# A change to a kernel

A Trainium2 kernel in raw Bass. Each change is traced through the code before it is run; then its result is given, and at the end why.

## The inputs

From the reference program:

~~~python
kernel_name = 'mk_prb_d1_jaxref_r4_2d5e0e'
~~~

The reference program's inputs, by name, type and shape:

~~~text
L0_attn_x: float32 [2, 2048, 512]
L0_attn_Wq: float32 [16, 32, 32]
L0_attn_Wdkv: float32 [16, 128, 32]
L0_attn_Wuk: float32 [16, 128, 32]
L0_attn_Wuv: float32 [16, 128, 32]
L0_attn_ln_g: float32 [16, 128]
L0_attn_ln_b: float32 [16, 128]
L0_attn_Wo_h: float32 [16, 32, 32]
L0_attn_Wo: float32 [512, 512]
L0_attn_bo: float32 [512]
L0_ffn_gate_w: float32 [512, 8]
L0_ffn_gate_b: float32 [8]
L0_ffn_expert_w: float32 [8, 512, 512]
L0_ffn_expert_b: float32 [8, 512]
~~~

## The kernel

This version passes the check below. Parts that the changes do not touch are left out, as marked.

~~~python
import numpy as np
import concourse.bass as bass
from concourse import mybir
from contextlib import ExitStack
def layer_kernel(nc, x, Wq, Wdkv, Wuk, Wuv, ln_g, ln_b, Wo_h, Wo, bo,
                 gate_w, gate_b, expert_w, expert_b, out):
    f32, f16, u32, i32 = mybir.dt.float32, mybir.dt.float16, mybir.dt.uint32, mybir.dt.int32
    ALU, ACT, AX = mybir.AluOpType, mybir.ActivationFunctionType, mybir.AxisListType.X
    ds = bass.ds
    B, S, E = x.shape
    H, L, HD = Wdkv.shape
    NE = gate_w.shape[1]
    P = 128
    KB = E // P
    HK = P // HD
    CH = 512
    CT = CH // P
    NC = S // CH
    ST = S // P
    BH = B * H
# ... lines 21 to 24 left out
    NT = B * ST
# ... lines 26 to 38 left out
    with ctx:
        def sb(name, shape, dt):
            return ctx.enter_context(nc.sbuf_tensor(name, shape, dt))
# ... lines 42 to 45 left out
        w_hi = sb("w_hi", [P, NE, KB * E], f16)
        w_lo = sb("w_lo", [P, NE, KB * E], f16)
        eb_bc = sb("eb_bc", [P, NE, E], f32)
        comb_hl = sb("comb_hl", [P, 2, KB, E], f16)
        bo_bc = sb("bo_bc", [P, E], f32)
# ... lines 51 to 57 stand in the diff
        eps = sb("eps", [P, 1], f32)
        ws_col = sb("ws_col", [P, 1], f32)
        deny = sb("deny", [P, P], f16)
        later = sb("later", [P, P], f16)
        iota = sb("iota", [P, PT], f32)
        chosen = sb("chosen", [P, TOP, NT, NE], f16)
        place = sb("place", [P, TOP, NT], u32)
        place_at = sb("place_at", [P, TOP, NT], u32)
        expert_of = sb("expert_of", [P, PT], i32)
        upper = sb("upper", [P, P], f16)
# ... lines 68 to 72 left out
        x_g0 = sb("x_g0", [P, 2 * E], f16)
        def carve(arena):
            at = [0]
            def take(n, dt=f32):
# ... lines 77 to 79 left out
                assert at[0] <= arena.shape[1], at[0]
                return a if dt == f32 else a.bitcast(dt)
            return take
        t0 = carve(arena1)
        t0(2 * CT * E)
        wdkv = t0(H * HD)
        wuk = t0(H * HD)
        wuv = t0(H * HD)
        wc = t0(H * HD)
# ... lines 89 to 94 stand in the diff
        b_t = t0(H)
        center = t0(P)
        bdo = t0(KB * P).rearrange("p (k c) -> p k c", k=KB)
        wo_raw = t0(4 * E).rearrange("p (n c) -> p n c", n=4)
# ... lines 99 to 106 stand in the diff
        x16 = tA(CT * 2 * E, f16).rearrange("p (t z c) -> p t z c", t=CT, z=2)
        xT = [tA(2 * KB * P, f16).rearrange("p (z k c) -> p z k c", z=2, k=KB) for _ in range(2)]
# ... lines 109 to 122 stand in the diff
        idxf = sb("idxf", [P, CT, 8], f32)
        attn = arena1[:, :].rearrange("p (t g d) -> p t g d", t=ST, g=BH)
        tB = carve(arena2)
        probs = [tB(2 * CH) for _ in range(4)]
        q_st = [tB(S, f16) for _ in range(2)]
        k_st = [tB(S, f16) for _ in range(2)]
        v_sb = [tB(ST * V1).rearrange("p (j f) -> p j f", j=ST) for _ in range(2)]
        ot = [tB(CH) for _ in range(2)]
# ... lines 131 to 150 left out
        xg_T = [tD(2 * KB * P, f16).rearrange("p (z k c) -> p z k c", z=2, k=KB) for _ in range(2)]
        y_sb = [tD(E) for _ in range(2)]
        xc = [tD(E) for _ in range(B)]
        o16 = [tD(2 * E, f16).rearrange("p (z c) -> p z c", z=2) for _ in range(B)]
        oT = [tD(2 * KB * P, f16).rearrange("p (z k c) -> p z k c", z=2, k=KB) for _ in range(B)]
        acc = [tD(E) for _ in range(B)]
        y_g = [[tD(E) for _ in range(TOP)] for _ in range(B)]
        x_g = [x_g0[:, :]] + [y_g[q // 2][q % 2].bitcast(f16) for q in range(1, AHEAD_G)]
        PS = ctx.enter_context(nc.psum_tensor("PS", [P, 8, CH], f32))
# ... lines 160 to 167 stand in the diff
            "counted cnt_ps cnt_done placed dveR id_zero id_done ids_in "
            "cur_done xg_in0 xg_in1 xg_in2 xg_in3 gt_ps gT_done z_ps half_done y_done y_st0 y_st1 "
            "xc_in0 xc_in1 o_hi_done o_lo_done otp_ps oT_done proj_ps yg_in0 yg_in1 gather_at acc_done out_done0 out_done1 dveE dve_z"
        ).split()}
        def linker(engine, semaphore, base=0):
            n = [0]
            def link(ins):
                n[0] += 1
                ins.then_inc(semaphore, 1)
                engine.wait_ge(semaphore, count(base + n[0]))
            return link, n
# ... lines 179 to 181 left out
        def count(n):
            return n + START
        def start(engine, part):
            for semaphore in [s[name] for name in s if name not in FROM_ZERO][part::5]:
                engine.sem_inc(semaphore, START)
# ... lines 187 to 192 left out
        block = ctx.enter_context(nc.Block())
        x_v = x.rearrange("b (g p) d -> b p g d", p=P)
        q_v = q_dram.rearrange("z (b k r) s -> z b r k s", b=B, k=KB)
# ... lines 196 to 202 stand in the diff
        def ahead_tile(i, p, o, more):
            q = p + o
            if q < 0 or (q >= PER_IT and not more):
                return None
            ii = i + q // PER_IT
            q %= PER_IT
            return ii * PER_IT + q, q // CT, q % CT, ii
        def run_tiles(engine, step):
            for p in range(-ROWS_AHEAD, 0):
# ... lines 212 to 217 left out
        QUERIES_AHEAD, TURN_AHEAD, ROWS_AHEAD = 2, 3, 4
# ... lines 219 to 230 left out
        UNITS = head_units()
        NU = len(UNITS)
        LAST = {max(k for k, un in enumerate(UNITS) if un[0] == c): c for c in range(NC)}
        FIRST = {min(k for k, un in enumerate(UNITS) if un[0] == c): c for c in range(NC)}
        PIECES = [(i, p, min(CH, P * (i + 1) - CH * p)) for i in range(ST) for p in range(i // CT + 1)]
        NP_ = len(PIECES)
        PV_LAG = 2
# ... lines 238 to 243 stand in the diff
        ND = len(DIAG)
        def parts(k):
            c, j, (wa, wb), off, _m = UNITS[k]
            return [(0, wa), (1, wb)] if off == CH else [(0, off + wb)]
        EXPS_TO = [sum(len(parts(q)) for q in range(k + 1)) for k in range(NU)]
        NX = EXPS_TO[-1]
        S2_RING, S1_RING = 3, 3
        assert NX % S2_RING == 0
        def exps(it, kk):
            u, k = divmod(kk, NU)
# ... lines 254 to 267 left out
        def _(sp):
            start(sp, 0)
            sp.dma_start(wdkv.rearrange("p (h d) -> p h d", h=H), Wdkv.rearrange("h l d -> l h d")).then_inc(s["w_in"], 16)
            sp.dma_start(wuk.rearrange("p (h d) -> p h d", h=H), Wuk.rearrange("h l d -> l h d")).then_inc(s["w_in"], 16)
            sp.dma_start(wuv.rearrange("p (h d) -> p h d", h=H), Wuv.rearrange("h l d -> l h d")).then_inc(s["w_in"], 16)
            sp.wait_ge(s["zeroed"], count(1))
            for j in range(HK):
                r = slice(HD * j, HD * (j + 1))
                sp.dma_start(bdq[r, :, r], Wq.rearrange("(k j) i o -> j i k o", j=HK)[j]).then_inc(s["wqo_in"], 16)
                sp.dma_start(bdo[r, :, r], Wo_h.rearrange("(k j) e d -> j e k d", j=HK)[j]).then_inc(s["wqo_in"], 16)
# ... lines 278 to 289 stand in the diff
                    sp.wait_ge(s["xn_done"], count(n + 1))
                    sp.dma_start(x_in[u], x_v[u][:, ds((ii + 1) * CT, CT), :]).then_inc(s[f"x_in{u}"], 16)
                at = ahead_tile(i, p, 0, more)
                if at and at[2] % 2:
                    n, u, tl, ii = at
                    h = tl // 2
                    sp.wait_ge(s["kl_done"], count(n + 1))
                    for z, a in enumerate((k_hi, k_lo)):
                        sp.dma_start(k_v[z][u][:, :, ds(ii * CH + h * 2 * P, 2 * P)],
                                     a[:, :, h * 2 * P:(h + 1) * 2 * P]).then_inc(s[f"k_out{h}"], 16)
                    if tl == CT - 1:
                        sp.wait_ge(s["v_done"], count(n + 1))
# ... lines 302 to 304 left out
                if at and at[2] % 2:
                    n, u, tl, ii = at
                    h = tl // 2
                    sp.wait_ge(s["xl_done"], count(n + 1))
                    sp.dma_start(xn_v[u][:, ds(ii * CT + h * 2, 2), :],
                                 x16[:, h * 2:h * 2 + 2].rearrange("p t z c -> p t (z c)")).then_inc(s[f"x_out{h}"], 16)
                at = ahead_tile(i, p, QUERIES_AHEAD, more)
                if at and at[2] % 2:
                    n, u, tl, ii = at
                    h = tl // 2
                    sp.wait_ge(s["ql_done"], count(n + 1))
# ... lines 316 to 319 left out
            wait_stored(sp)
            def load_head(bh, u):
                for st, dram, order in ((q_st[u], q_dram, (0, 0, 1)), (k_st[u], k_dram, (0, 1, 0))):
                    for g, z in enumerate(order):
                        sp.dma_start(st[HD * g:HD * (g + 1), :], dram[z][ds(bh * HD, HD), :]).then_inc(s[f"ld{u}"], 16)
                sp.dma_start(v_sb[u], v_dram[ds(bh, 1), :, :, :].rearrange("o r j f -> (o r) j f")).then_inc(s[f"ld{u}"], 16)
            def max_row(sh, w, c):
                sp.wait_ge(s["mx_done"], count(sh * NC + c + 1))
                sp.sem_inc(s["row_at"], 1)
                for b in range(P // TR):
                    sp.dma_start(q_st[w][3 * HD:3 * HD + 1, c * CH:(c + 1) * CH].rearrange("o (r b i) -> o b r i", r=CT, i=TR)[:, b],
                                 mxT[TR * b:TR * b + CT, c, :]).then_inc(s[f"row_in{c}"], 16)
            def head_moves(sh, u, loads, more):
# ... lines 333 to 343 stand in the diff
                max_row(0, 0, c)
            for u in range(2):
                head_moves(u, u, u > 0, True)
            with sp.Fori(1, BH // 2 - 1) as it:
                for u in range(2):
                    head_moves(it * 2 + u, u, True, True)
            head_moves(BH - 2, 0, True, True)
            head_moves(BH - 1, 1, False, False)
            with sp.Fori(0, PT // 2) as i:
                for u in range(2):
                    sp.wait_ge(s["y_done"], count(i * 2 + u + 1))
                    sp.dma_start(y_dram[ds((i * 2 + u) * P, P), :], y_sb[u]).then_inc(s[f"y_st{u}"], 16)
            def residual(i, u):
                sp.dma_start(xc[u], xc_v[u][ds(i, 1), :, :].rearrange("t p d -> (t p) d")).then_inc(s[f"xc_in{u}"], 16)
            def result(i, u):
                sp.wait_ge(s["acc_done"], count(i * B + u + 1))
                sp.dma_start(out_v[u][ds(i, 1), :, :].rearrange("t p d -> (t p) d"), acc[u]).then_inc(s[f"out_done{u}"], 16)
# ... lines 361 to 368 left out
            for w in range(B):
                sp.wait_ge(s[f"out_done{w}"], count(16 * ST))
        @block.gpsimd
        def _(pool):
            g = nc.gpsimd
            start(pool, 1)
            link, _n = linker(pool, s["pool_link"])
# ... lines 376 to 385 left out
            g.sem_inc(s["zeroed"], 1)
            g.iota(iota[:], [[1, PT]], base=0, channel_multiplier=0, allow_small_or_imprecise_dtypes=True)
            g.iota(token_id[:], [[P, NT]], base=0, channel_multiplier=1)
            link(g.memset(zero_ids[:], 0))
            g.affine_select(out=upper[:], in_=upper[:], compare_op=ALU.is_gt, fill=0.0, base=0,
                            pattern=[[1, P]], channel_multiplier=-1)
            for m in (ident, ident16):
                g.affine_select(out=m[:], in_=m[:], compare_op=ALU.not_equal, fill=1.0, base=0,
                                pattern=[[-1, P]], channel_multiplier=1)
            g.affine_select(out=center, in_=center, compare_op=ALU.not_equal, fill=1.0 - 1.0 / L, base=0,
                            pattern=[[-1, P]], channel_multiplier=1)
            g.affine_select(out=deny[:], in_=deny[:], compare_op=ALU.not_equal, fill=FAR, base=0,
# ... lines 398 to 417 stand in the diff
                    pool.wait_ge(s["rs_done"], count(n + 1))
                    pool.wait_ge(s["tr2_ps"], count(n - 1))
                    g.tensor_tensor(xr[tl % 2].rearrange("p (h d) -> p h d", h=H), xn[:, tl, :].rearrange("p (h d) -> p h d", h=H),
                                    rs[tl % 2][:].unsqueeze(2).to_broadcast([P, H, HD]), ALU.mult).then_inc(s["xr_done"], 1)
            assert CT == KB
# ... lines 423 to 431 left out
            def mask(it, kk):
                c, j, _w, off, _m = UNITS[kk % NU]
                pool.wait_ge(s["exp_done"], count(exps(it, kk)))
                pool.sem_inc(s["mask_at"], 1)
                both = probs[kk % 4][:, 0:2 * off].rearrange("p (a s) -> p a s", a=2)
                wm, step = (2 * P, -P) if (c, j) == (0, 0) else (P, 0)
                g.affine_select(out=both[:, :, 0:wm], in_=both[:, :, 0:wm], compare_op=ALU.is_ge, fill=nought, base=0,
                                pattern=[[step, 2], [1, wm]], channel_multiplier=-1).then_inc(s["mask_done"], 1)
            def add_halves(it, q):
                pool.wait_ge(s["turned_done"], count(it * (2 * NC) + q + 1))
                pool.wait_ge(s["norm_done"], count(it * (2 * NC) + q))
                pool.sem_inc(s["sum_at"], 1)
                g.tensor_tensor(whole, turn2[:, q % 2, :, 0], turn2[:, q % 2, :, 1], ALU.add).then_inc(s["sum_done"], 1)
            def norm(it, q):
                u, c = divmod(q, NC)
                pool.wait_ge(s["rden_done"], count(it * (2 * NC) + q + 1))
# ... lines 448 to 455 stand in the diff
                    if 0 <= hk and (hk < 2 * NU or more) and hk % NU in LAST:
                        add_halves(it, (hk // NU) * NC + LAST[hk % NU])
                    hk = kk - NORM_LAG
                    if 0 <= hk and hk % NU in LAST:
                        norm(it, (hk // NU) * NC + LAST[hk % NU])
                    if ids_from is not None and ids_from + n < TOP * NT:
# ... lines 462 to 465 left out
            assert 2 * len(SPAN) >= TOP * NT
            pool.wait_ge(s["id_done"], 16 * TOP * NT)
            pool.dma_start(ids[:], id_dram.rearrange("(p t) o -> p (t o)", p=P)).then_inc(s["ids_in"], 16)
            with pool.Fori(2, BH // 2 - 1) as it:
# ... lines 470 to 475 stand in the diff
                    if first and q == 1:
                        pool.wait_ge(s["norm_done"], count(NC * BH))
                    pool.wait_ge(s["gt_ps"], count(n - AHEAD_G + 1))
                    g.tensor_copy(cur_id[:, q:q + 1], ids[:, ds(n, 1)]).then_inc(s["cur_done"], 1)
                    pool.wait_ge(s["cur_done"], count(n + 1))
                    pool.sem_inc(s["gather_at"], 1)
# ... lines 482 to 489 left out
            with pool.Fori(0, ST) as i:
                for u in range(B):
                    n = i * B + u
                    pool.wait_ge(s["acc_done"], count(n - 1))
                    g.tensor_copy(cur[:, TOP * u:TOP * (u + 1)],
                                  place[:, :, ds(i + u * ST, 1)].rearrange("p k o -> p (k o)")).then_inc(s["cur_done"], 1)
                    pool.wait_ge(s["cur_done"], count(PT + n + 1))
                    pool.sem_inc(s["gather_at"], 1)
# ... lines 498 to 502 left out
        def _(act):
            a = nc.scalar
            start(act, 2)
            with nc.allow_non_contiguous_dma(reason="small per-head vectors, once"):
                act.dma_start(g_t, ln_g.rearrange("h l -> l h")).then_inc(s["g_in"], 16)
                act.dma_start(b_t, ln_b.rearrange("h l -> l h")).then_inc(s["g_in"], 16)
# ... lines 509 to 514 left out
            a.activation(eb_bc[:].rearrange("p e c -> p (e c)"), eb_bc[:].rearrange("p e c -> p (e c)"), ACT.Copy,
                         scale=1.0 / TOP).then_inc(s["eb_done"], 1)
            for k in range(KB):
                act.wait_ge(s["wot_ps"], count(k + 1))
                a.activation(wo_t[:, k, :], PS[:, 6 + k % 2, :], ACT.Copy).then_inc(s["wot_done"], 1)
# ... lines 520 to 528 stand in the diff
                    n, u, tl, ii = at
                    act.wait_ge(s["tr2_ps"], count(n + 1))
                    act.wait_ge(s["vv_ps"], count(n - 1))
                    a.activation(xrT[tl % 2].rearrange("p k c -> p (k c)"), PS[:, 4, :], ACT.Copy).then_inc(s["xrt_done"], 1)
                at = ahead_tile(i, p, ROWS_AHEAD, more)
                if at:
                    n, u, tl, ii = at
                    act.wait_ge(s["xn_done"], count(n + 1))
                    act.wait_ge(s["tp_ps"], count(n - CT + 1))
                    act.wait_ge(s[f"x_out{tl // 2}"], count((ii * B + u) * 16))
                    a.activation(x16[:, tl, 0], xn[:, tl], ACT.Copy).then_inc(s["xh_done"], 1)
                at = ahead_tile(i, p, QUERIES_AHEAD, more)
                if at:
                    n, u, tl, ii = at
                    act.wait_ge(s["q_ps"], count(n + 1))
                    act.wait_ge(s[f"q_out{tl // 2}"], count((ii * B + u) * 32))
                    a.activation(q_hi[:, :, tl * P:(tl + 1) * P], PS[:, 1, :].rearrange("p (k c) -> p k c", k=KB), ACT.Copy,
                                 scale=1.0 / WS).then_inc(s["qh_done"], 1)
                at = ahead_tile(i, p, 0, more)
                if at:
# ... lines 549 to 558 stand in the diff
                                 ACT.Copy).then_inc(s["v_done"], 1)
                at = ahead_tile(i, p, TURN_AHEAD, more)
                if at:
                    n, u, tl, ii = at
                    act.wait_ge(s["tp_ps"], count(n + 1))
                    act.wait_ge(s["g_ps"], count(n - 1))
                    a.activation(xT[tl % 2].rearrange("p z k c -> p (z k c)"), PS[:, 2:4, :].rearrange("p z c -> p (z c)"),
                                 ACT.Copy).then_inc(s["xt_done"], 1)
                at = ahead_tile(i, p, QUERIES_AHEAD, more)
                if at:
                    n, u, tl, ii = at
                    act.wait_ge(s["var_done"], count(n + 1))
                    act.wait_ge(s["rs_done"], count(n - 1))
# ... lines 572 to 579 stand in the diff
                    tk = kk - SUM_LAG
                    if 0 <= tk and (tk < 2 * NU or more) and tk % NU in LAST:
                        q = (tk // NU) * NC + LAST[tk % NU]
                        act.wait_ge(s["tr_ps"], count(it * (2 * NC) + q + 1))
                        act.wait_ge(s["sum_done"], count(it * (2 * NC) + q - 1))
                        a.activation(turn2[:, q % 2], PS[:, 6 + q % 2, :].rearrange("p (t a f) -> p t a f", t=CT, a=2)[:, :, :, 0:V1],
                                     ACT.Copy).then_inc(s["turned_done"], 1)
                    if kk < 2 * NU or more:
                        k = kk % NU
                        act.wait_ge(s["pv_done"], count(it * (2 * NU) + kk - 3))
                        for x, (a_, w) in enumerate(parts(k)):
                            act.wait_ge(s["s2_ps"], count(exps(it, kk) - len(parts(k)) + x + 1))
# ... lines 592 to 594 left out
                    if 0 <= pk and (pk < 2 * NU or more) and pk % NU in LAST:
                        q = (pk // NU) * NC + LAST[pk % NU]
                        act.wait_ge(s["pv_done"], count(it * (2 * NU) + pk + 1))
                        act.wait_ge(s["tr_ps"], count(it * (2 * NC) + q - 1))
                        a.activation(ot[q % 2][0:2 * HD + V1, :], PS[0:2 * HD + V1, 6 + q % 2, :], ACT.Copy).then_inc(s["ot_done"], 1)
# ... lines 600 to 603 left out
            def turned(n, u):
                act.wait_ge(s["gt_ps"], count(n + 1))
                act.wait_ge(s["z_ps"], count(n - 1))
                a.activation(xg_T[u].rearrange("p z k c -> p (z k c)"),
                             PS[:, 4 + 2 * u:6 + 2 * u, :].rearrange("p z c -> p (z c)"), ACT.Copy).then_inc(s["gT_done"], 1)
# ... lines 609 to 611 left out
            def first_piece(i, u):
                n = i * B + u
                act.wait_ge(s["otp_ps"], count(n - 1))
                a.activation(o16[u][:, 0].rearrange("p (h d) -> p h d", h=H),
                             attn[:, ds(i, 1), u * H:(u + 1) * H, :].rearrange("p t h d -> p (t h) d"),
                             ACT.Copy).then_inc(s["o_hi_done"], 1)
            def turned_heads(n, u):
                act.wait_ge(s["otp_ps"], count(n + 1))
                act.wait_ge(s["proj_ps"], count(n - 1))
                a.activation(oT[u].rearrange("p z k c -> p (z k c)"),
                             PS[:, 4 + 2 * u:6 + 2 * u, :].rearrange("p z c -> p (z c)"), ACT.Copy).then_inc(s["oT_done"], 1)
# ... lines 623 to 631 left out
        def _(dve):
            v = nc.vector
            start(dve, 3)
            link, n0 = linker(dve, s["dve0"])
            def means(u, ii, tiles):
                if 0 in tiles:
                    dve.wait_ge(s[f"x_in{u}"], count((ii + 1) * 16))
                for t in tiles:
                    v.bn_stats(stats[:, t, :], x_in[u][:, t, :])
# ... lines 641 to 655 stand in the diff
            v.tensor_copy(wc, PS[:, 0, :]).then_inc(s["wc_done"], 1)
            dve.wait_ge(s["gate_in"], count(32))
            link(v.tensor_scalar(gw_raw[:], gw_raw[:], WS, None, ALU.mult))
            link(v.tensor_copy(gw_hl[:, :, 0], gw_raw[:]))
            v.tensor_tensor(gw_hl[:, :, 1], gw_raw[:], gw_hl[:, :, 0], ALU.subtract).then_inc(s["gates_done"], 1)
            means(0, 0, range(CT))
            dve.wait_ge(s["fold_ps"], count(1))
            for b, bd, scale in ((2, bdg, WS / L), (1, bdk, 1.0), (3, bdv, 1.0)):
# ... lines 664 to 672 stand in the diff
            link(v.tensor_tensor(gwuk, bdo.rearrange("p k c -> p (k c)"), bv_bc[:], ALU.mult))
            v.reduce_sum(bo_c, gwuk.rearrange("p (k c) -> p k c", k=KB), AX).then_inc(s["boc_done"], 1)
            link(v.tensor_scalar(bdq, bdq, WS, None, ALU.mult))
            v.tensor_copy(bdg_hl[:, 0], bdg)
            link(v.tensor_copy(bdq_hl[:, 0], bdq))
            v.tensor_tensor(bdg_hl[:, 1], bdg, bdg_hl[:, 0], ALU.subtract)
            v.tensor_tensor(bdq_hl[:, 1], bdq, bdq_hl[:, 0], ALU.subtract).then_inc(s["bd_done"], 1)
            dve.wait_ge(s["bias_in"], count(32))
            link(v.tensor_scalar(bo_bc[:], bo_bc[:], 1.0 / TOP, None, ALU.mult))
            dve.wait_ge(s["bob_ps"], count(1))
            v.scalar_tensor_tensor(out=bo_bc[:], in0=PS[:, 2, :], scalar=1.0 / TOP, in1=bo_bc[:],
                                   op0=ALU.mult, op1=ALU.add).then_inc(s["bob_done"], 1)
            for k in range(KB):
                dve.wait_ge(s["comb_hi"], count(k + 1))
                v.scalar_tensor_tensor(out=comb_hl[:, 1, k, :], in0=PS[:, 4 + k, :], scalar=WS, in1=comb_hl[:, 0, k, :],
                                       op0=ALU.mult, op1=ALU.subtract).then_inc(s["comb_done"], 1)
            dve.wait_ge(s["consts"], count(1))
            for u in range(2):
                last = v.memset(v_st[u][:, :, :, HD:V1], 1.0)
# ... lines 692 to 718 stand in the diff
                    dve.wait_ge(s["prod_done"], count(n + 1))
                    v.reduce_sum(var[tl % 2][:], prod.rearrange("p (h d) -> p h d", h=H), AX).then_inc(s["var_done"], 1)
                    dve.wait_ge(s["qh_done"], count(n + 1))
                    v.scalar_tensor_tensor(out=q_lo[:, :, tl * P:(tl + 1) * P], in0=PS[:, 1, :].rearrange("p (k c) -> p k c", k=KB),
                                           scalar=1.0 / WS, in1=q_hi[:, :, tl * P:(tl + 1) * P],
                                           op0=ALU.mult, op1=ALU.subtract).then_inc(s["ql_done"], 1)
                at = ahead_tile(i, p, 0, more)
# ... lines 726 to 736 stand in the diff
                    dve.wait_ge(s["sd_done"], count(n + 1))
                    dve.wait_ge(s["xr_done"], count(n - 1))
                    v.reciprocal(rs[tl % 2][:], sd[tl % 2][:]).then_inc(s["rs_done"], 1)
                if at and at[2] == CT - 1:
                    lnk, cnt = linker(dve, s["dve_gates"], (ii * B + u) * 2)
                    dve.wait_ge(s["g_ps"], count(n + 1))
                    G = PS[:, 7, 0:CT * 2 * NE].rearrange("p (t z e) -> p t z e", t=CT, z=2)
                    lnk(v.scalar_tensor_tensor(out=lg[:], in0=G[:, :, 0, :], scalar=1.0 / WS,
                                               in1=gb_bc[:].unsqueeze(1).to_broadcast([P, CT, NE]), op0=ALU.mult, op1=ALU.add))
                    v.scalar_tensor_tensor(out=lg[:], in0=G[:, :, 1, :], scalar=1.0 / WS, in1=lg[:],
                                           op0=ALU.mult, op1=ALU.add).then_inc(s["lg_done"], 1)
# ... lines 748 to 764 left out
            lnk, cnt = linker(dve, s["dveR"])
# ... lines 766 to 768 left out
            v.tensor_tensor(r_m16.rearrange("p (g e) -> p g e", e=NE), chosen[:, 0], chosen[:, 1], ALU.add).then_inc(s["counted"], 1)
# ... lines 770 to 772 left out
            v.tensor_copy(r_tot.rearrange(eg, e=NE), PS[:, 7, NT * NE:2 * NT * NE].rearrange("p (g e) -> p e g", e=NE)).then_inc(s["cnt_done"], 1)
# ... lines 774 to 790 left out
            for k in range(TOP):
                lnk(v.tensor_tensor(r_tmp.rearrange(ge, e=NE), chosen[:, k], r_slot.rearrange(ge, e=NE), ALU.mult))
                lnk(v.reduce_sum(r_f[:, k * NT:(k + 1) * NT], r_tmp.rearrange(ge, e=NE), AX))
            v.tensor_copy(place[:].rearrange("p k g -> p (k g)"), r_f)
            lnk(v.tensor_copy(r_int, r_f))
            lnk(v.tensor_scalar(r_int2, r_int, P - 1, None, ALU.bitwise_and))
            lnk(v.tensor_copy(r_tmp[:, 0:NT * TOP], r_int2))
            lnk(v.tensor_scalar(r_int2, r_int, 7, None, ALU.arith_shift_right))
            lnk(v.tensor_copy(r_f, r_int2))
            v.scalar_tensor_tensor(out=place_at[:].rearrange("p k g -> p (k g)"), in0=r_tmp[:, 0:NT * TOP], scalar=float(PT),
                                   in1=r_f, op0=ALU.mult, op1=ALU.add)
            for e in range(NE):
# ... lines 803 to 809 stand in the diff
            v.memset(pm[:], LOWEST)
            v.memset(mx16[:], 0.0)
            v.memset(PS[:, 6:8, :], 0.0).then_inc(s["b_zero"], 1)
            dve.wait_ge(s["b_zero"], count(1))
            def piece(sh, n):
                i, p, w = PIECES[n]
                c, r = divmod(i, CT)
                dve.wait_ge(s["s1_ps"], count(sh * NP_ + n + 1))
                v.reduce_max(pm[:, c, r, p:p + 1], PS[:, S1_BANK[n], 0:w], AX).then_inc(s["s1_done"], 1)
                if n in CHUNK_END:
                    lnk, cnt = linker(dve, s["dveM"], (sh * NC + c) * 2)
                    dve.wait_ge(s["s1_done"], count(sh * NP_ + n + 1))
                    lnk(v.reduce_max(mx[:, c, :], pm[:, c, :, :], AX))
                    lnk(v.tensor_scalar(mx16[:, c, 0:CT], mx[:, c, :], 1.0 / MS, None, ALU.mult))
                    dve.wait_ge(s[f"row_in{c}"], count(sh * 16 * (P // TR)))
                    v.transpose(mxT[:, c, :], mx16[:, c, :]).then_inc(s["mx_done"], 1)
            def invert(it, q):
                dve.wait_ge(s["sum_done"], count(it * (2 * NC) + q + 1))
                dve.wait_ge(s["norm_done"], count(it * (2 * NC) + q))
                v.reciprocal(rden[:], whole[:, :, HD:V1]).then_inc(s["rden_done"], 1)
# ... lines 830 to 846 left out
            with dve.Fori(0, PT // 2) as i:
                for u in range(2):
# ... lines 849 to 852 left out
                    v.scalar_tensor_tensor(out=y_sb[u], in0=PS[:, u, :], scalar=1.0 / (WS * TOP),
                                           in1=eb_bc[:, ds(e, 1), :].rearrange("p e c -> p (e c)"),
                                           op0=ALU.mult, op1=ALU.add).then_inc(s["half_done"], 1)
                    dve.wait_ge(s["half_done"], count(n + 1))
                    v.scalar_tensor_tensor(out=y_sb[u], in0=y_sb[u], scalar=0.0, in1=bo_bc[:],
                                           op0=ALU.max, op1=ALU.add).then_inc(s["y_done"], 1)
            def second_piece(i, u):
                n = i * B + u
                dve.wait_ge(s["o_hi_done"], count(n + 1))
                v.tensor_tensor(o16[u][:, 1].rearrange("p (h d) -> p h d", h=H),
                                attn[:, ds(i, 1), u * H:(u + 1) * H, :].rearrange("p t h d -> p (t h) d"),
                                o16[u][:, 0].rearrange("p (h d) -> p h d", h=H), ALU.subtract).then_inc(s["o_lo_done"], 1)
            def sums(i, u):
                n = i * B + u
                lnk, cnt = linker(dve, s["dveE"], n * 2)
# ... lines 868 to 873 left out
                v.tensor_tensor(acc[u], acc[u], y_g[u][1], ALU.add).then_inc(s["acc_done"], 1)
# ... lines 875 to 883 left out
        def _(pe):
            t = nc.tensor
            start(pe, 4)
            pe.wait_ge(s["consts"], count(1))
            pe.wait_ge(s["w_in"], count(48))
# ... lines 889 to 897 stand in the diff
                t.matmul(PS[:, 2, c], wc[:, c], wc[:, c], start=True, stop=True)
                t.matmul(PS[:, 1, c], wc[:, c], gwuk[:, c], start=True, stop=True)
                last = t.matmul(PS[:, 3, c], wc[:, c], gwuv[:, c], start=True, stop=True)
# ... lines 901 to 909 left out
            pe.wait_ge(s["wqo_in"], count(16 * 2 * HK))
# ... lines 911 to 919 left out
            pe.wait_ge(s["bd_done"], count(1))
            def step(i, p, more):
                at = ahead_tile(i, p, 0, more)
                if at:
                    n, u, tl, ii = at
                    pe.wait_ge(s["xr_done"], count(n + 1))
                    pe.wait_ge(s["xrt_done"], count(n))
                    for k in range(KB):
                        last = t.transpose(PS[:, 4, k * P:(k + 1) * P], xr[tl % 2][:, k * P:(k + 1) * P], ident[:])
                    last.then_inc(s["tr2_ps"], 1)
                at = ahead_tile(i, p, QUERIES_AHEAD, more)
                if at:
                    n, u, tl, ii = at
                    pe.wait_ge(s["xt_done"], count(n + 1))
                    pe.wait_ge(s["prod_done"], count(n))
# ... lines 935 to 940 left out
                    last.then_inc(s["y_ps"], 1)
                    pe.wait_ge(s["ql_done"], count(n))
# ... lines 943 to 946 left out
                    last.then_inc(s["q_ps"], 1)
                    if tl == 0:
                        pe.wait_ge(s["lg_done"], count(ii * B + u))
                    for k in range(KB):
                        for z in range(2):
                            last = t.matmul(PS[:, 7, tl * 2 * NE:(tl + 1) * 2 * NE], x_[:, z, k, :],
                                            gw_hl[:, k].rearrange("p y e -> p (y e)"),
                                            start=(k, z) == (0, 0), stop=(k, z) == (KB - 1, 1))
                    last.then_inc(s["g_ps"], 1)
                at = ahead_tile(i, p, 0, more)
                if at:
                    n, u, tl, ii = at
# ... lines 959 to 965 stand in the diff
                        last = t.matmul(PS[:, 6, k * P:(k + 1) * P], xrT[tl % 2][:, k, :], bdv[:, k, :], start=True, stop=True)
                    last.then_inc(s["vv_ps"], 1)
                at = ahead_tile(i, p, TURN_AHEAD, more)
                if at:
                    n, u, tl, ii = at
                    pe.wait_ge(s["xl_done"], count(n + 1))
                    pe.wait_ge(s["xt_done"], count(n))
                    for z in range(2):
                        for k in range(KB):
                            last = t.matmul(PS[:, 2 + z, k * P:(k + 1) * P], x16[:, tl, z, k * P:(k + 1) * P], ident16[:],
                                            start=True, stop=True)
                    last.then_inc(s["tp_ps"], 1)
# ... lines 978 to 980 left out
            t.matmul(PS[:, 7, NT * NE:2 * NT * NE], ones16, r_m16, start=True, stop=True).then_inc(s["cnt_ps"], 1)
# ... lines 982 to 987 left out
            def piece(sh, w, n, first):
                i, p, wd = PIECES[n]
                if not (first and n < S1_RING):
                    pe.wait_ge(s["s1_done"], count(sh * NP_ + n + 1 - S1_BACK[n]))
# ... lines 992 to 997 left out
            def heads(it, more, span):
                for kk in span:
                    u, k = divmod(kk, NU)
                    beside = []
                    if kk < 2 * NU or more:
# ... lines 1003 to 1009 left out
                        for a in range(2):
                            x = 0 if lone else a
                            if a == x:
                                pe.wait_ge(s["exp_done"], count(exps(it, kk) - len(parts(k)) + x + 1 - S2_RING))
# ... lines 1014 to 1054 left out
            heads(BH // 2 - 1, False, SPAN)
            pe.wait_ge(s["norm_done"], count(NC * BH))
            def turn(n, i, q):
                u = q % 2
                pe.wait_ge(s[f"xg_in{q}"], (i + 1) * 16)
                pe.wait_ge(s["gT_done"], count(n - 1))
                for z in range(2):
                    for k in range(KB):
                        last = t.matmul(PS[:, 4 + 2 * u + z, k * P:(k + 1) * P], x_g[q][:, z * E + k * P:z * E + (k + 1) * P],
# ... lines 1064 to 1069 stand in the diff
                    if q < AHEAD_G - 1 or more:
                        turn(n + 1, i + (q + 1) // AHEAD_G, (q + 1) % AHEAD_G)
                    e = pe.value_load(expert_of[0:1, ds(n, 1)], min_val=0, max_val=NE - 1)
# ... lines 1073 to 1075 left out
                    for q_, (k, z, y) in enumerate(terms):
                        w = (w_hi, w_lo)[y]
# ... lines 1078 to 1130 left out
~~~

## The check

Each version is built for the chip and then run in the instruction-level simulator with its race detector on. The run must end, and the outputs must be finite and agree with the reference within bounds. A version can fail by a data race, a semaphore race, a deadlock, NaN or inf, wrong values, a read of memory that it has not written, or a refusal by the build. The simulator fills memory that was never written with NaN and refuses most reads of bytes that still belong to an earlier tile.

## Change 1, to the kernel above

~~~diff
--- before.py
+++ after.py
@@ -51,7 +51,7 @@
         bv_bc = sb("bv_bc", [P, E], f32)
         ident = sb("ident", [P, P], f32)
         ident16 = sb("ident16", [P, P], f16)
-        bk = sb("bk", [P, KB], f32)
+        ones2 = sb("ones2", [HD + 1, P], f16)
         gw_hl = sb("gw_hl", [P, KB, 2, NE], f16)
         gw_raw = sb("gw_raw", [P, KB, NE], f32)
         gb_bc = sb("gb_bc", [P, NE], f32)
@@ -89,6 +89,7 @@
         gwuk = t0(H * HD)
         gwuv = t0(H * HD)
         bwuv = t0(H * HD)
+        bwuk = t0(H * HD)
         ones = t0(P)
         bo_c = t0(KB)
         g_t = t0(H)
@@ -99,8 +100,8 @@
         wo_t = t0(KB * E).rearrange("p (k c) -> p k c", k=KB)
         tA = carve(arena2)
         q_hi, q_lo, k_hi, k_lo = (tA(KB * CH, f16).rearrange("p (k s) -> p k s", k=KB) for _ in range(4))
+        bk_hl = tA(E, f16)
         v_st = [tA(CT * H * V1).rearrange("p (h t f) -> p h t f", t=CT, h=H) for _ in range(2)]
-        stage = [tA(E) for _ in range(2)]
         tA = carve(arena1)
         x_in = [tA(CT * E).rearrange("p (t c) -> p t c", t=CT) for _ in range(2)]
         xn = tA(CT * E).rearrange("p (t c) -> p t c", t=CT)
@@ -109,14 +110,14 @@
         xr = [tA(E) for _ in range(2)]
         xrT = [tA(KB * P).rearrange("p (k c) -> p k c", k=KB) for _ in range(2)]
         prod = tA(E)
-        tA(E + 2 * P + 64)
+        tA(2 * E + 2 * P + 64)
         bdq_hl, bdg_hl = (tA(2 * KB * P, f16).rearrange("p (z k c) -> p z k c", z=2, k=KB) for _ in range(2))
         bdq, bdk, bdg, bdv = (tA(KB * P).rearrange("p (k c) -> p k c", k=KB) for _ in range(4))
         var, sd, rs = ([sb(f"{name}{u}", [P, H], f32) for u in range(2)] for name in ("var", "sd", "rs"))
         stats = sb("stats", [P, CT, 6], f32)
-        mv = sb("mv", [P, CT, 2], f32)
+        mv = sb("mv", [P, 2, CT, 2], f32)
         sd4 = sb("sd4", [P, CT], f32)
-        rs4 = sb("rs4", [P, CT], f32)
+        rs4 = sb("rs4", [P, 2, CT], f32)
         lg = sb("lg", [P, CT, NE], f32)
         top8 = sb("top8", [P, CT, 8], f32)
         idx8 = sb("idx8", [P, CT, 8], u32)
@@ -160,8 +161,8 @@
         s = {n: sem(n) for n in (
             "eb_done w_in wqo_in g_in wo_in gate_in bias_in boc_done bob_ps bob_done zeroed consts wc_ps wc_done gw_done fold_ps fold_done bk_ps bk_done bv_ps bv_done "
             "wot_ps wot_done comb_ps comb_hi comb_done gates_done dve0 "
-            "bd_done x_in0 x_in1 stage_in0 stage_in1 stage_free pool_link mv_done sd4_done xn_done xh_done xl_done tp_ps "
-            "xt_done y_ps q_ps g_ps prod_done var_done sd_done rs_done xr_done tr2_ps xrt_done qh_done ql_done "
+            "bd_done x_in0 x_in1 stage_in scaled stage_free pool_link mv_done sd4_done rs4_done xn_done xh_done xl_done tp_ps "
+            "row_from xt_done y_ps q_ps g_ps prod_done var_done sd_done rs_done xr_done tr2_ps xrt_done qh_done ql_done "
             "k_ps kh_done kl_done vv_ps v_done lg_done dve_rows dve_gates x_out0 x_out1 q_out0 q_out1 k_out0 k_out1 v_out0 v_out1 "
             "ld0 ld1 b_zero s1_ps s1_done mx_done row_at row_in0 row_in1 row_in2 row_in3 s2_ps exp_done mask_at mask_done "
             "dveM pv_done ot_done tr_ps turned_done sum_at sum_done rden_done norm_at norm_done "
@@ -196,7 +197,11 @@
         k_v = k_dram.rearrange("z (b k r) s -> z b r k s", b=B, k=KB)
         v_v = v_dram.rearrange("(b h) r j f -> b r h (j f)", b=B)
         xn_v = xn_dram.rearrange("(b g p) d -> b p g d", b=B, p=P)
-        ew_v = expert_w.rearrange("e (k p) o -> p e k o", p=P)
+        ew_v = expert_w.rearrange("e (k p) o -> p (e k) o", p=P)
+        w_hi_v = w_hi[:, :, :].rearrange("p e (k o) -> p (e k) o", k=KB)
+        w_lo_v = w_lo[:, :, :].rearrange("p e (k o) -> p (e k) o", k=KB)
+        stage = x_g0[:, :].bitcast(f32)
+        assert NE * KB == BH
         out_v = out.rearrange("b (t p) d -> b t p d", p=P)
         xc_v = x.rearrange("b (t p) d -> b t p d", p=P)
         PER_IT = B * CT
@@ -238,6 +243,7 @@
         S1_FROM = 8
         SUM_LAG = PV_LAG + 2
         NORM_LAG = PV_LAG + 3
+        SPLIT = (13, 14, 15)
         LEAD = range(NORM_LAG)
         SPAN = range(NORM_LAG, 2 * NU + NORM_LAG)
         DIAG = {k: d for d, k in enumerate(k for k, un in enumerate(UNITS) if un[4])}
@@ -278,12 +284,6 @@
             for u in range(B):
                 sp.dma_start(x_in[u], x_v[u][:, 0:CT, :]).then_inc(s[f"x_in{u}"], 16)
             def step(i, p, more):
-                at = ahead_tile(i, p, 1, more)
-                if at:
-                    n, u, tl, ii = at
-                    sp.wait_ge(s["stage_free"], count(n - 1))
-                    sp.dma_start(stage[tl % 2], ew_v[:, ds(ii * B + u, 1), tl, :].rearrange("p e o -> p (e o)")
-                                 ).then_inc(s[f"stage_in{tl % 2}"], 16)
                 at = ahead_tile(i, p, ROWS_AHEAD - 1, more)
                 if at and at[2] == CT - 1 and more:
                     n, u, tl, ii = at
@@ -333,11 +333,12 @@
                 if loads:
                     sp.wait_ge(s["pv_done"], count(NU * sh))
                     load_head(sh + 1, 1 - u)
+                sp.wait_ge(s["stage_free"], count(sh))
+                sp.dma_start(stage, ew_v[:, ds(sh, 1), :].rearrange("p n o -> p (n o)")).then_inc(s["stage_in"], 16)
                 max_row(sh, u, 3)
                 if more:
                     for c in range(NC - 1):
                         max_row(sh + 1, 1 - u, c)
-            sp.wait_ge(s["stage_free"], count(NT))
             load_head(0, 0)
             load_head(1, 1)
             for c in range(NC - 1):
@@ -398,20 +399,18 @@
                             pattern=[[-1, P]], channel_multiplier=1)
             g.affine_select(out=later[:], in_=later[:], compare_op=ALU.is_ge, fill=-FAR, base=0,
                             pattern=[[-1, P]], channel_multiplier=1).then_inc(s["consts"], 1)
-            base = _n[0]
             def step(i, p, more):
-                at = ahead_tile(i, p, 0, more)
-                if at:
-                    n, u, tl, ii = at
-                    lnk, cnt = linker(pool, s["pool_link"], n + base)
-                    w = stage[tl % 2]
-                    pool.wait_ge(s[f"stage_in{tl % 2}"], count((ii * (PER_IT // 2) + u * (CT // 2) + tl // 2 + 1) * 16))
-                    hi = w_hi[:, ds(ii * B + u, 1), tl * E:(tl + 1) * E].rearrange("p e c -> p (e c)")
-                    lo = w_lo[:, ds(ii * B + u, 1), tl * E:(tl + 1) * E].rearrange("p e c -> p (e c)")
-                    g.tensor_tensor(hi, w, ws_col[:].to_broadcast([P, E]), ALU.mult)
-                    lnk(g.tensor_tensor(w, w, ws_col[:].to_broadcast([P, E]), ALU.mult))
-                    g.tensor_tensor(lo, w, hi, ALU.subtract).then_inc(s["stage_free"], 1)
-                    assert cnt[0] == 1
+                at = ahead_tile(i, p, ROWS_AHEAD, more)
+                if at:
+                    n, u, tl, ii = at
+                    if tl == 0:
+                        pool.wait_ge(s["rs4_done"], count(ii * B + u + 1))
+                    pool.wait_ge(s["xr_done"], count(n - CT + 1))
+                    pool.sem_inc(s["row_from"], 1)
+                    g.tensor_scalar(xn[:, tl, :], x_in[u][:, tl, :], mv[:, u, tl, 0:1], rs4[:, u, tl:tl + 1],
+                                    ALU.subtract, ALU.mult).then_inc(s["xn_done"], 1)
+                    pool.wait_ge(s["xh_done"], count(n + 1))
+                    g.tensor_tensor(x16[:, tl, 1], xn[:, tl], x16[:, tl, 0], ALU.subtract).then_inc(s["xl_done"], 1)
                 at = ahead_tile(i, p, QUERIES_AHEAD, more)
                 if at:
                     n, u, tl, ii = at
@@ -448,8 +447,22 @@
                 pool.sem_inc(s["norm_at"], 1)
                 g.tensor_tensor(attn[:, CT * c:CT * (c + 1), ds(it * 2 + u, 1), :].rearrange("p t o d -> p t (o d)"),
                                 whole[:, :, 0:HD], rden[:].to_broadcast([P, CT, HD]), ALU.mult).then_inc(s["norm_done"], 1)
+            def split(it, kk):
+                u, k = divmod(kk, NU)
+                n = it * 2 + u
+                hi, lo = (w[:, ds(n, 1), :].rearrange("p n o -> p (n o)") for w in (w_hi_v, w_lo_v))
+                if k == SPLIT[0]:
+                    pool.wait_ge(s["stage_in"], count((n + 1) * 16))
+                    g.tensor_tensor(hi, stage, ws_col[:].to_broadcast([P, E]), ALU.mult)
+                if k == SPLIT[1]:
+                    g.tensor_tensor(stage, stage, ws_col[:].to_broadcast([P, E]), ALU.mult).then_inc(s["scaled"], 1)
+                if k == SPLIT[2]:
+                    pool.wait_ge(s["scaled"], count(n + 1))
+                    g.tensor_tensor(lo, stage, hi, ALU.subtract).then_inc(s["stage_free"], 1)
             def heads(it, more, span, ids_from):
                 for n, kk in enumerate(span):
+                    if kk < 2 * NU and kk % NU in SPLIT:
+                        split(it, kk)
                     if (kk < 2 * NU or more) and kk % NU in DIAG:
                         mask(it, kk)
                     hk = kk - SUM_LAG
@@ -470,6 +483,7 @@
                 heads(it, True, SPAN, None)
             heads(BH // 2 - 1, False, SPAN, None)
             pool.wait_ge(s["ids_in"], 16)
+            pool.wait_ge(s["stage_free"], count(BH))
             def gathers(i, first):
                 for q in range(AHEAD_G):
                     n = i * AHEAD_G + q
@@ -520,9 +534,9 @@
             for k in range(KB):
                 act.wait_ge(s["comb_ps"], count(k + 1))
                 a.activation(comb_hl[:, 0, k, :], PS[:, 4 + k, :], ACT.Copy, scale=WS).then_inc(s["comb_hi"], 1)
-            def spread(chunk):
+            def spread(chunk, u):
                 act.wait_ge(s["mv_done"], count(chunk + 1))
-                a.activation(sd4[:], mv[:, :, 1], ACT.Sqrt, bias=eps[:]).then_inc(s["sd4_done"], 1)
+                a.activation(sd4[:], mv[:, u, :, 1], ACT.Sqrt, bias=eps[:]).then_inc(s["sd4_done"], 1)
             def step(i, p, more):
                 at = ahead_tile(i, p, 0, more)
                 if at:
@@ -549,10 +563,8 @@
                     n, u, tl, ii = at
                     act.wait_ge(s["k_ps"], count(n + 1))
                     act.wait_ge(s[f"k_out{tl // 2}"], count((ii * B + u) * 32))
-                    for k in range(KB):
-                        last = a.activation(k_hi[:, k, tl * P:(tl + 1) * P], PS[:, 5, k * P:(k + 1) * P], ACT.Identity,
-                                            bias=bk[:, k:k + 1])
-                    last.then_inc(s["kh_done"], 1)
+                    a.activation(k_hi[:, :, tl * P:(tl + 1) * P], PS[:, 5, :].rearrange("p (k c) -> p k c", k=KB),
+                                 ACT.Copy).then_inc(s["kh_done"], 1)
                     act.wait_ge(s["vv_ps"], count(n + 1))
                     act.wait_ge(s[f"v_out{u}"], count(ii * 16))
                     a.activation(v_st[u][:, :, tl, 0:HD], PS[:, 6, :].rearrange("p (h d) -> p h d", h=H),
@@ -572,8 +584,8 @@
                     a.activation(sd[tl % 2][:], var[tl % 2][:], ACT.Sqrt, bias=eps[:], scale=1.0 / WS).then_inc(s["sd_done"], 1)
                 at = ahead_tile(i, p, ROWS_AHEAD + 1, more)
                 if at and at[2] == 0:
-                    spread(at[3] * B + at[1])
-            spread(0)
+                    spread(at[3] * B + at[1], at[1])
+            spread(0, 0)
             run_tiles(act, step)
             def heads(it, more, span):
                 for kk in span:
@@ -641,15 +653,16 @@
                 if CT - 1 not in tiles:
                     return
                 v.drain()
+                dve.wait_ge(s["xn_done"], count((ii * B + u - 1) * CT))
                 for t in range(CT):
-                    last = v.bn_aggr(mv[:, t, :], stats[:, t, :])
+                    last = v.bn_aggr(mv[:, u, t, :], stats[:, t, :])
                 last.then_inc(s["mv_done"], 1)
             dve.wait_ge(s["g_in"], count(32))
             dve.wait_ge(s["w_in"], count(48))
             def per_head(t):
                 return t.rearrange("p (h d) -> p h d", h=H)
             v.memset(ones, 1.0)
-            for w, vec, r in ((wuk, g_t, gwuk), (wuv, g_t, gwuv), (wuv, b_t, bwuv)):
+            for w, vec, r in ((wuk, g_t, gwuk), (wuv, g_t, gwuv), (wuv, b_t, bwuv), (wuk, b_t, bwuk)):
                 last = v.tensor_tensor(per_head(r), per_head(w), vec.unsqueeze(2).to_broadcast([P, H, HD]), ALU.mult)
             last.then_inc(s["gw_done"], 1)
             dve.wait_ge(s["wc_ps"], count(1))
@@ -664,9 +677,11 @@
                 for j in range(HK):
                     r = slice(HD * j, HD * (j + 1))
                     v.tensor_scalar(bd[r, :, r], PS[r, b, :].rearrange("p (k c) -> p k c", k=KB)[:, :, r], scale, None, ALU.mult)
-            for j in range(HK):
-                r = slice(HD * j, HD * (j + 1))
-                v.tensor_copy(bk[r, :], PS[r, 4, 0:H].rearrange("p (k j) -> p k j", k=KB)[:, :, j])
+            link(v.tensor_copy(bk_hl[0:HD + 1, :], PS[0:HD + 1, 4, :]))
+            link(v.tensor_tensor(bk_hl[HD:HD + 1, :], PS[HD:HD + 1, 4, :], bk_hl[HD:HD + 1, :], ALU.subtract))
+            v.memset(ones2[:], 0.0)
+            for r in (0, HD):
+                v.memset(ones2[r:r + 1, :], 1.0)
             v.tensor_copy(bv_bc[:], PS[:, 5, :]).then_inc(s["fold_done"], 1)
             dve.wait_ge(s["wqo_in"], count(16 * 2 * HK))
             dve.wait_ge(s["fold_done"], count(1))
@@ -692,27 +707,16 @@
             link(last)
             def step(i, p, more):
                 at = ahead_tile(i, p, ROWS_AHEAD, more)
-                if at:
-                    n, u, tl, ii = at
-                    chunk = ii * B + u
-                    if tl == 0:
-                        lnk, cnt = linker(dve, s["dve_rows"], chunk)
-                        dve.wait_ge(s["sd4_done"], count(chunk + 1))
-                        lnk(v.reciprocal(rs4[:], sd4[:]))
-                    dve.wait_ge(s["xr_done"], count(n - CT + 1))
-                    v.tensor_scalar(xn[:, tl, :], x_in[u][:, tl, :], mv[:, tl, 0:1], rs4[:, tl:tl + 1],
-                                    ALU.subtract, ALU.mult).then_inc(s["xn_done"], 1)
+                if at and at[2] == 0:
+                    n, u, tl, ii = at
+                    dve.wait_ge(s["sd4_done"], count(ii * B + u + 1))
+                    v.reciprocal(rs4[:, u, :], sd4[:]).then_inc(s["rs4_done"], 1)
                 at = ahead_tile(i, p, QUERIES_AHEAD, more)
                 if at:
                     n, u, tl, ii = at
                     dve.wait_ge(s["y_ps"], count(n + 1))
                     dve.wait_ge(s["sd_done"], count(n - 1))
                     v.tensor_tensor(prod, PS[:, 0, :], xn[:, tl, :], ALU.mult).then_inc(s["prod_done"], 1)
-                at = ahead_tile(i, p, ROWS_AHEAD, more)
-                if at:
-                    n, u, tl, ii = at
-                    dve.wait_ge(s["xh_done"], count(n + 1))
-                    v.tensor_tensor(x16[:, tl, 1], xn[:, tl], x16[:, tl, 0], ALU.subtract).then_inc(s["xl_done"], 1)
                 at = ahead_tile(i, p, QUERIES_AHEAD, more)
                 if at:
                     n, u, tl, ii = at
@@ -726,11 +730,9 @@
                 if at:
                     n, u, tl, ii = at
                     dve.wait_ge(s["kh_done"], count(n + 1))
-                    for k in range(KB):
-                        c = slice(tl * P, (tl + 1) * P)
-                        last = v.scalar_tensor_tensor(out=k_lo[:, k, c], in0=PS[:, 5, k * P:(k + 1) * P], scalar=bk[:, k:k + 1],
-                                                      in1=k_hi[:, k, c], op0=ALU.add, op1=ALU.subtract)
-                    last.then_inc(s["kl_done"], 1)
+                    c = slice(tl * P, (tl + 1) * P)
+                    v.tensor_tensor(k_lo[:, :, c], PS[:, 5, :].rearrange("p (k c) -> p k c", k=KB), k_hi[:, :, c],
+                                    ALU.subtract).then_inc(s["kl_done"], 1)
                 at = ahead_tile(i, p, QUERIES_AHEAD, more)
                 if at:
                     n, u, tl, ii = at
@@ -803,7 +805,6 @@
                 lnk(v.scalar_tensor_tensor(out=r_exp, in0=iota[:], scalar=r_cum[:, e:e + 1], in1=r_exp,
                                            op0=ALU.is_ge, op1=ALU.add))
             v.tensor_scalar(expert_of[:], r_exp, float(NE - 1), None, ALU.min).then_inc(s["placed"], 1)
-            dve.wait_ge(s["stage_free"], count(NT))
             wait_stored(dve)
             for w in range(2):
                 v.memset(k_st[w][3 * HD:3 * HD + 1, :].bitcast(f32), float(np.full(2, -MS, np.float16).view(np.float32)[0]))
@@ -889,9 +890,7 @@
             t.matmul(PS[:, 0, :], center, wdkv, start=True, stop=True).then_inc(s["wc_ps"], 1)
             pe.wait_ge(s["gw_done"], count(1))
             t.matmul(PS[:, 5, :], ones, bwuv, start=True, stop=True)
-            for k in range(KB):
-                c = slice(P * k, P * (k + 1))
-                t.matmul(PS[:, 4, HK * k:HK * (k + 1)], wuk[:, c], b_t[:, HK * k:HK * (k + 1)], start=True, stop=True)
+            t.matmul(PS[:, 4, :], ones, bwuk, start=True, stop=True)
             pe.wait_ge(s["wc_done"], count(1))
             for k in range(KB):
                 c = slice(P * k, P * (k + 1))
@@ -959,7 +958,9 @@
                     pe.wait_ge(s["xrt_done"], count(n + 1))
                     pe.wait_ge(s["kl_done"], count(n))
                     for k in range(KB):
-                        last = t.matmul(PS[:, 5, k * P:(k + 1) * P], bdk[:, k, :], xrT[tl % 2][:, k, :], start=True, stop=True)
+                        t.matmul(PS[:, 5, k * P:(k + 1) * P], bdk[:, k, :], xrT[tl % 2][:, k, :], start=True, stop=False)
+                        last = t.matmul(PS[:, 5, k * P:(k + 1) * P], bk_hl[0:HD + 1, k * P:(k + 1) * P], ones2[0:HD + 1, :],
+                                        start=False, stop=True)
                     last.then_inc(s["k_ps"], 1)
                     pe.wait_ge(s["v_done"], count(n))
                     for k in range(KB):
@@ -1064,6 +1065,7 @@
                                         ident16[:], start=True, stop=True)
                 last.then_inc(s["gt_ps"], 1)
             pairs = ((0, 0), (1, 0), (0, 1))
+            pe.wait_ge(s["stage_free"], count(BH))
             def experts(i, more):
                 for q in range(AHEAD_G):
                     n, u = i * AHEAD_G + q, q % 2
~~~

### Trace

1. Hunks, in order.
- `bk` becomes `ones2` [HD+1, P] f16.
- `bwuk` is added to the `t0` carve of arena1.
- `bk_hl` (E f16) enters the arena2 carve before `v_st`; `stage[0..1]` leaves it.
- The arena1 pad grows by E.
- `mv` and `rs4` gain a batch index u.
- Semaphores `stage_in scaled rs4_done row_from` are added; `stage_in0/1` go.
- `ew_v`, `w_hi_v`, `w_lo_v` are indexed by (e k); `stage` is `x_g0` viewed as f32; `assert NE * KB == BH`.
- `SPLIT = (13, 14, 15)`.
- SP: the stage load moves into `head_moves`; the wait `stage_free >= NT` goes.
- Pool row step: the weight split goes; the `xn` and `x16[:, tl, 1]` writes arrive from DVE.
- Pool `split` runs inside `heads`; a wait `stage_free >= BH` precedes the gathers.
- ACT: `spread` takes u; `k_hi` is one Copy of bank 5.
- DVE: `means` waits on `xn_done`; `bwuk`, `bk_hl`, `ones2` are written; `rs4_done` is raised; `k_lo` loses its bias; the `stage_free` wait goes.
- PE: bank 4 becomes `ones @ bwuk`; bank 5 gets a second matmul per k; a wait `stage_free >= BH` precedes `experts`.

2. Shapes. `assert CT == KB` with CT = 512/128 = 4 gives E = 512. The names `row_in0..3` give NC = 4, ST = 16. The suffixes 0 and 1 give B = 2, so NT = 32. The old split covered experts `ii * B + u` = 0..7, so NE = 8, BH = 32, H = 16. Bank 0 holds `wc` of H*HD = 512 columns, so HD = 32. Partitions 0 and 32 are quadrant starts, so `bk_hl[HD:HD + 1]` and `ones2[r:r + 1]` begin at the base of quadrants 0 and 1.

3. Layout. `bwuk` shifts the later `t0` buffers by E and the pad grows by the same E, so `bdq..bdv` keep their distance from `wo_t`. `stage` is 2E f16 = E f32, matching one (e k) row.

4. Bias values. Bank 4 holds, on every partition, the sum over l of `wuk * b_t`. Row 0 of `bk_hl` is the f16 high part, row 32 the remainder. `ones2` is 1 on rows 0 and 32 and 0 elsewhere, so the second matmul adds high plus low to each channel partition. Rows 1..31 are finite copies times zero. For each k the `start=True` matmul clears the bank's bits and sets its own columns, and the `start=False` one follows at once on those columns. Earlier k groups are finished, so the sums hold.

5. Neighbours of the new memsets on DVE. The printed lines are:
`v.memset(ones2[:], 0.0)`
`for r in (0, HD): v.memset(ones2[r:r + 1, :], 1.0)`
The first writes partitions 0..32, 128 f16 columns. The second writes partition 0, the same columns, and the third partition 32. Does anything order the zero write before the ones? The zero memset has no `then_inc`, no `link`, and no wait or `v.drain()` follows it. The two instructions just above use `link` for their overlap on row 32 of `bk_hl`; these three do not.
The Trainium skill, "VectorE: DVE Perf Modes", says the per-op drain is a start-to-start gap and not a data-visibility fence, and that consecutive DVE ops need a semaphore for a read after a write. About completion order of two DVE writes to the same bytes, the Trainium skill does not say. Queue order alone therefore cannot be claimed to order them.
Some printed DVE pairs over one buffer elsewhere carry a link: `link(v.tensor_scalar(gw_raw...))`, `lnk(v.tensor_copy(r_int, r_f))`. The unlinked memsets `pm`, `mx16`, `PS[:, 6:8, :]` write disjoint memory. So rows 0 and 32 of `ones2` each receive two writes with no semaphore between them, on every schedule, in the setup phase.

6. Readers of `ones2` and `bk_hl`. PE reads them after `pe.wait_ge(s["bd_done"], count(1))`. `bd_done` is raised after DVE's own `dve.wait_ge(s["fold_done"], count(1))` and further links. The `bk_hl` writes are linked. DVE's read of bank 4 sits behind `fold_ps`, as the old `bk` copy did; that increment is in lines 901 to 909, left out.

7. Pool row step. For n = 0: `rs4_done >= 1`, then `xn_done` = 1, ACT writes `x16[:, 0, 0]` and raises `xh_done`, Pool raises `xl_done`. For n = 5 (tl = 1), `xr_done >= 2` is Pool's own increment from two steps earlier. `xr_done(1)` follows `rs_done`, `sd_done`, `var_done`, `prod_done`, so DVE's `prod` read of `xn[:, 1]` is finished. ACT's read is covered by Pool's earlier wait `xh_done >= 2`. `x16[:, tl, 1]` is written after `xh_done`, and ACT waited on `tp_ps` and `x_out` first. For n = 31, `xr_done >= 28` is reachable. Operands are all SBUF, legal on GpSimd.
Pool's `xr` read of `xn` follows `rs_done`, which chains back through `y_ps`, `xt_done`, `tp_ps` to `xl_done`.

8. `mv`, `rs4`, `sd4`. Chunk c waits `xn_done >= (c - 1) * 4` before rewriting `mv[:, u]`: c = 2 needs 4, all of chunk 0, the previous user of u = 0; c = 7 needs 24, chunk 5. `rs4[:, u]` is rewritten after `sd4_done(c + 1)`, which follows `mv_done`, so the same wait covers it. `sd4` is single: `spread(c + 1)` must follow the reciprocal of chunk c. ACT has by then waited on `xn_done` for chunk c tiles, which follow `rs4_done >= c + 1`. SP refills `x_in[u]` after `xn_done >= n + 1`; whether DVE's `bn_stats` read is done follows from `mv_done` upstream of that chunk's `xn`.

9. The split. Head 0: SP passes `stage_free >= 0`, loads row 0, `stage_in` = 16. Pool at k = 13 reads `stage` into `hi`, at 14 scales `stage` in place, at 15 waits `scaled >= 1` and writes `lo`. The 13/14 pair is a read then a write with no semaphore of its own, on the same partitions per core, in the order the removed block had. Head 31: `stage_in >= 512`, `stage_free` reaches 32 = BH, matching the Pool and PE waits, provided NU > 15 and NORM_LAG = 5 <= 13. `head_units` is left out. SP's wait for head sh needs split(sh - 1) at k = 15, which depends on nothing SP issues later.

10. Removed waits. SP's and DVE's `stage_free >= NT` guarded `stage` in arena2, which no longer lives there; `wait_stored` remains on both. `bk_hl` is last read by the `k_ps` matmuls, upstream of `kl_done` and `k_out`, so `wait_stored` covers its reuse. Pool's `base` went with its only user.

11. Weighing. The counts in steps 7 to 10 close, and the values in step 4 agree with the old bias. The `stage` pair in step 9 is a possible concern but comes late. The overlapping `ones2` memsets of step 5 come first, in setup, and lack ordering on every schedule. The forecast is that the race detector reports a write-after-write race on `ones2` between the zero memset and the memset of row 0.

Verdict before the run: it fails with a data race (chance of passing: 30 in 100).

### Result

The version failed with a data race.

~~~text
RaceCondition: Single-core race (core 0)
WRITE(ones2) without proper synchronization with prior op WRITE(ones2) which is DVE instruction #32, but this WRITE is only synchronized with DVE instructions through #31.
Prior Instruction I-3219 : DVE Memset wait:S[dve0]>=8 out=[dt.uint32@ones2_set:[[64, 33], [1, 64]]] mode=Const constant=0 
Current Instruction I-3220 : DVE Memset out=[dt.float16@ones2_set:[[128, 1], [1, 128]]] mode=Const constant=15360 
~~~

## Trying a fix

Step 5 found it: prior I-3219, DVE instruction #32, zeroes 33 partitions of `ones2`; current I-3220 sets partition 0 to 1.0, synchronized only through #31. A completion wait after the zero memset must order it before both row memsets, which `link` supplies.

~~~diff
--- before.py
+++ after.py
@@ -680,5 +680,5 @@
             link(v.tensor_copy(bk_hl[0:HD + 1, :], PS[0:HD + 1, 4, :]))
             link(v.tensor_tensor(bk_hl[HD:HD + 1, :], PS[HD:HD + 1, 4, :], bk_hl[HD:HD + 1, :], ALU.subtract))
-            v.memset(ones2[:], 0.0)
+            link(v.memset(ones2[:], 0.0))
             for r in (0, HD):
                 v.memset(ones2[r:r + 1, :], 1.0)
~~~

The link raises `dve0` on completion of the zero memset and makes DVE wait before the two memsets of 1.0. Those write partitions 0 and 32, disjoint from each other, so one link serves both. The linker counts itself, so later waits shift along with it, unless a left-out line fixes that count. No space changes. The main risk is a second fault in the row step or the split, hidden so far because the run stopped in setup. Chance of passing: 76 in 100.

The patched version passed the check.

The pass confirms that one `link` on the zero memset orders it before both memsets of 1.0, and that no further fault within the check's reach was hidden; the patched version was not run on a chip. The patch cures the fault. It adds one increment and one wait on DVE in setup, and keeps every part of the change.

## Why change 1 failed

The deciding rule comes from the message: to the race detector, two DVE writes to the same bytes must be synchronized, and queue order does not count. Before the change these lines had no such pair: the old loop filled `bk` with copies into separate partition ranges, one for each j.

Harm on a chip is unsettled. The Trainium skill, "VectorE: DVE Perf Modes", reports stale reads after same-engine writes; that measurement is of a read, not of a second write. If the zero landed last on row 0, on row 32 or on both, the key bias would lose its high part, its remainder or both (not run).

The trace in hindsight. Steps 5 and 11 decided it, and they hold: they named the unlinked zero memset and forecast the pair that was reported. Step 6 rested on left-out lines for `fold_ps`, and step 9 on `head_units` for NU > 15. The "possible concern" of step 9, the 13/14 `stage` pair, stands unchanged in the patched version, so the check accepts it. That settles nothing about the chip.

To carry over. In raw Bass, when one DVE instruction writes bytes that an earlier DVE instruction also wrote, check that the completion of the first is ordered before the second, for example by a completion increment and a wait on it. Queue order alone does not satisfy the race detector.
